# A change to a kernel

A Trainium2 kernel in raw Bass. Each change is traced through the code before it is run; then its result is given, and at the end why.

## The inputs

The reference program's inputs, by name, type and shape:

~~~text
x: float32 [32, 64, 128]
ctx_768: float32 [32, 64, 96]
L0_xattn_Wq: float32 [128, 1024]
L0_xattn_Wk: float32 [96, 1024]
L0_xattn_Wv: float32 [96, 1024]
L0_xattn_Wo: float32 [1024, 128]
L0_xattn_bo: float32 [128]
L0_ffn_Wg: float32 [128, 16]
L0_ffn_bg: float32 [16]
L0_ffn_W1: float32 [16, 128, 512]
L0_ffn_b1: float32 [16, 512]
L0_ffn_W2: float32 [16, 512, 128]
L0_ffn_b2: float32 [16, 128]
L1_xattn_Wq: float32 [128, 128]
L1_xattn_Wk: float32 [128, 96]
L1_xattn_Wv: float32 [128, 96]
L1_xattn_Wo: float32 [128, 128]
L1_xattn_bo: float32 [128]
L1_ffn_Wqkv: float32 [6, 128, 3072]
L1_ffn_q_scale: float32 [6, 64]
L1_ffn_k_scale: float32 [6, 64]
L1_ffn_Wo: float32 [6, 1024, 128]
L1_ffn_ln_g: float32 [6, 128]
L1_ffn_ln_b: float32 [6, 128]
L1_ffn_W1: float32 [6, 128, 682]
L1_ffn_b1: float32 [6, 682]
L1_ffn_W2: float32 [6, 341, 128]
L1_ffn_b2: float32 [6, 128]
~~~

## The kernel

This version passes the check below. Parts that the changes do not touch are left out, as marked.

~~~python
from contextlib import ExitStack
import numpy as np
import concourse.bass as bass
from concourse import mybir
F32 = mybir.dt.float32
BF16 = mybir.dt.bfloat16
I32 = mybir.dt.int32
ALU = mybir.AluOpType
ACT = mybir.ActivationFunctionType
AX_X = mybir.AxisListType.X
P = 128
D = 128
BATCH, SEQ = 32, 64
TILES = BATCH * SEQ // P
CTX_D = 96
HEADS, HEAD_D = 16, 64
INNER = HEADS * HEAD_D
PAIRS = HEADS // 2
XHEADS, XHEAD_D = 4, 32
EXPERTS, HIDDEN = 16, 512
CAP = BATCH * SEQ // EXPERTS
SLOTS = EXPERTS * CAP
DEPTH = 6
WINDOW = 32
FF = D * 4 * 2 // 3
FF_CHUNKS = 3
GROUP = 4
LN_EPS = 1e-5
NORM_FLOOR = 1e-24
LN_SHIFT = 17
MASKED = -1e30
C_IDENT, C_SHIFT, C_TRI, C_ONES, C_MASK = 0, 128, 256, 384, 512
C_ROPE, C_EXPERT, C_END = 576, 832, 848
# ... lines 34 to 36 left out
    def __init__(self, sem, value):
        self.sem, self.value = sem, value
class Queue:
    def __init__(self, counts):
        self.steps, self.waited, self.counts = [], {}, counts
    def wait(self, *marks):
        for m in marks:
            if isinstance(m, (list, tuple)):
                self.wait(*m)
            elif m is not None and self.waited.get(m.sem, 0) < m.value:
                self.waited[m.sem] = m.value
                self.steps.append((None, m.sem, m.value))
    def do(self, instruction, sem=None, by=1):
        self.steps.append((instruction, sem, by))
        if sem is None:
            return None
        self.counts[sem] = self.counts.get(sem, 0) + by
        return Mark(sem, self.counts[sem])
    def play(self, engine, sems):
        for instruction, sem, value in self.steps:
            if instruction is None:
                engine.wait_ge(sems[sem], value)
            elif sem is None:
                instruction(engine)
            else:
                instruction(engine).then_inc(sems[sem], value)
class Ring:
    def __init__(self, buffers):
        self.buffers, self.free, self.turn = buffers, [[] for _ in buffers], -1
    def take(self):
        self.turn = (self.turn + 1) % len(self.buffers)
        free, self.free[self.turn] = self.free[self.turn], None
        assert free is not None, "a buffer is taken before its last use is written down"
        return self.turn, self.buffers[self.turn], free
    def done(self, n, *marks):
        self.free[n] = list(marks)
def build(nc, t, out):
    counts = {}
    pe, act, dve, pool, sp = (Queue(counts) for _ in range(5))
    ctx = ExitStack()
    with ctx:
        def sb(name, shape, dt=F32):
            return ctx.enter_context(nc.sbuf_tensor(name, shape, dt))
        x = sb("x", [P, TILES, D])
        x_in = sb("x_in", [P, TILES, D])
        ctx_t = sb("ctx_t", [CTX_D, BATCH * SEQ])
        const = sb("const", [P, C_END])
        cols = sb("cols", [P, B_END])
        rows = sb("rows", [1, R_END])
        scales = sb("scales", [P, 2, DEPTH, HEAD_D])
        rope = sb("rope", [P, DEPTH, 4, HEAD_D])
        ff_bias = sb("ff_bias", [P, DEPTH, D])
        tri_b = sb("tri_b", [P, P], BF16)
        ones_b = sb("ones_b", [P, P], BF16)
        w_in = [sb(f"w_in{n}", [P, 3 * INNER]) for n in range(2)]
        w_out = [sb(f"w_out{n}", [P, PAIRS, D]) for n in range(2)]
        w_ff1 = [sb(f"w_ff1{n}", [P, 2 * FF_CHUNKS, P]) for n in range(2)]
        w_ff2 = [sb(f"w_ff2{n}", [P, FF_CHUNKS, D]) for n in range(2)]
        wx = sb("wx", [P, 4, D])
        wg = sb("wg", [D, EXPERTS])
        def ring(name, n, shape, dt=F32):
            return Ring([sb(f"{name}{i}", shape, dt) for i in range(n)])
        r_stat = ring("stat", 8, [P, 12])
        r_xn = ring("xn", 4, [P, D])
        r_xt = ring("xt", 5, [P, P])
        r_raw = ring("raw", 2, [P, INNER])
        r_sq = ring("sq", 2, [P, INNER])
        r_cos = ring("cos", 4, [P, INNER])
        r_sin = ring("sin", 2, [P, INNER])
        r_norm = ring("norm", 2, [P, 3, 2, HEADS])
        wide_rings = {
            "q": ring("qt", 1, [P, PAIRS, P]), "k": ring("kt", 1, [P, PAIRS, P]), "v": ring("v", 4, [P, INNER]),
            "p": ring("p", 2, [P, INNER]), "pt": ring("pt", 1, [P, INNER]), "ot": ring("ot", 1, [P, PAIRS, P])}
        narrow_rings = {
            "q": ring("xqt", 2, [P, 1, P]), "k": ring("xkt", 2, [P, 1, P]), "v": ring("xv", 3, [P, D]),
            "p": ring("xp", 2, [P, 2 * P]), "pt": ring("xpt", 1, [P, 2 * P]), "ot": ring("xot", 1, [P, 1, P])}
        rings_of = {"A": wide_rings, "L": wide_rings, "X": narrow_rings}
        r_soft = ring("soft", 5, [P, 3 * HEADS])
        r_ffx = ring("ffx", 1, [P, GROUP * P])
        r_gate = ring("gate", 2, [P, GROUP * P])
        r_hid = ring("hid", 1, [P, FF_CHUNKS, GROUP * P])
        r_big = Ring([ctx.enter_context(nc.psum_tensor(f"big{i}", [P, 1024], F32)) for i in range(3)])
        r_small = Ring([ctx.enter_context(nc.psum_tensor(f"small{i}", [P, 512], F32)) for i in range(2)])
        ident = const[:, C_IDENT:C_IDENT + P]
        shift = const[:, C_SHIFT:C_SHIFT + P]
        ones_row = const[0:1, C_ONES:C_ONES + P]
        m_const = sp.do(lambda e: e.dma_start(const[:, :], t["const"]), "const_loaded", 16)
        x_loaded = []
        x_d = t["x"].rearrange("(t p) d -> p t d", p=P)
        for q in range(4):
            a, b = 4 * q, 4 * q + 4
            x_loaded += 4 * [sp.do(lambda e, a=a, b=b: e.dma_start(x[:, a:b, :], x_d[:, a:b, :]),
                                   f"x_loaded{q}", 16)]
        for n, name in enumerate(("wq", "wk", "wv")):
            k = D if n == 0 else CTX_D
            m_wa = sp.do(lambda e, n=n, k=k, name=name: e.dma_start(
                w_in[1][0:k, n * INNER:(n + 1) * INNER], t[name]), "first_weights", 16)
        m_wa = sp.do(lambda e: e.dma_start(
            w_out[1][:, :, :], t["wo"].rearrange("(j p) n -> p j n", p=P)), "first_weights", 16)
        m_ctx = sp.do(lambda e: e.dma_start(ctx_t[:, :], t["ctx_t"]), "context_loaded", 16)
        for dst, src in ((cols[:, :], t["cols"]), (rows[:, :], t["rows"]), (wx[:, :, :], t["wx"]),
                         (wg[:, :], t["wg"]), (scales[:, :, :, :], t["scales"].to_broadcast([P, 2, DEPTH, HEAD_D])),
                         (ff_bias[:, :, :], t["ff_bias"].to_broadcast([P, DEPTH, D]))):
            m_param = sp.do(lambda e, dst=dst, src=src: e.dma_start(dst, src), "parameters_loaded", 16)
        layer_free = [[], []]
        layer_loaded = {}
        def load_layer(n):
            b = n % 2
            sp.wait(layer_free[b])
            sem = f"layer_weights{b}"
            sp.do(lambda e: e.dma_start(w_in[b][:, :], t["wqkv"][n]), sem, 16)
            sp.do(lambda e: e.dma_start(w_out[b][:, :, :], t["lwo"][n].rearrange("(j p) n -> p j n", p=P)), sem, 16)
            sp.do(lambda e: e.dma_start(w_ff1[b][:, :, :], t["ff1"][n]), sem, 16)
            layer_loaded[n] = sp.do(lambda e: e.dma_start(
                w_ff2[b][:, :, :], t["ff2"][n].rearrange("(c p) n -> p c n", p=P)), sem, 16)
        load_layer(0)
        dve.wait(m_const)
        for dst, at, n in ((tri_b, C_TRI, P), (ones_b, C_ONES, P)):
            m_bf = dve.do(lambda e, dst=dst, at=at, n=n: e.tensor_copy(dst[:, :], const[:, at:at + n]), "bf16_constants")
        pool.wait(m_const, m_param)
        for n in range(DEPTH):
            for s in range(2):
                base = const[:, C_ROPE + 2 * s * HEAD_D:C_ROPE + 2 * (s + 1) * HEAD_D]
                m_rope = pool.do(lambda e, n=n, s=s, base=base: e.tensor_tensor(
                    rope[:, n, 2 * s, :], base[:, 0:HEAD_D], scales[:, s, n, :], ALU.mult), "rope_tables")
                half = HEAD_D // 2
                for h in range(2):
                    m_rope = pool.do(lambda e, n=n, s=s, base=base, h=h: e.tensor_tensor(
                        rope[:, n, 2 * s + 1, h * half:(h + 1) * half],
                        base[:, HEAD_D + h * half:HEAD_D + (h + 1) * half],
                        scales[:, s, n, (1 - h) * half:(2 - h) * half], ALU.mult), "rope_tables")
        x_ready = list(x_loaded)
        x_read = [[] for _ in range(TILES)]
        exp_tables = lambda: act.do(lambda e: e.preload_act_table_set("natural_log_exp_and_others"))
        exp_tables()
        def norm_factors(src, mark):
            sn, st, sfree = r_stat.take()
            dve.wait(mark, sfree)
            m = dve.do(lambda e: e.bn_stats(st[:, 0:6], src), "norm_stats")
            dve.wait(m)
            m = dve.do(lambda e: e.bn_aggr(st[:, 6:8], st[:, 0:6]), "norm_stats")
            act.wait(m)
            m = act.do(lambda e: e.activation(st[:, 8:9], st[:, 7:8], ACT.Ln, bias=st[:, 9:10]), "log")
            act.wait(m)
            m = act.do(lambda e: e.activation(st[:, 8:9], st[:, 8:9], ACT.Exp, scale=-0.5), "inverse_root")
            return sn, st, m
        def layer_norm(src, factors, place=None):
            sn, st, m = factors
            n, xn, free = r_xn.take() if place is None else (None, None, None)
            dve.wait(m, free)
            dst = xn[:, :] if place is None else place
            m = dve.do(lambda e: e.tensor_scalar(dst, src, st[:, 6:7], st[:, 8:9], ALU.subtract, ALU.mult),
                       "normalized")
            r_stat.done(sn, m)
            return n, xn, m
# ... lines 192 to 197 left out
        def transposed(src, mark):
            ps_n, ps, ps_free = r_small.take()
            pe.wait(mark, ps_free, m_const)
            m_read = pe.do(lambda e: e.transpose(ps[:, 0:P], src, ident), "tile_turned")
            n, xt, free = r_xt.take()
            act.wait(m_read, free)
            m = act.do(lambda e: e.activation(xt[:, :], ps[:, 0:P], ACT.Copy), "tile_copied")
            r_small.done(ps_n, m)
            return n, xt, m, m_read
        def evacuate(ps_n, ps, width, ring_to, mark, sem):
            n, dst, free = ring_to.take()
            flat = dst[:, :] if len(dst.shape) == 2 else dst[:, :, :].rearrange("p a b -> p (a b)")
            act.wait(mark, free)
            m = act.do(lambda e: e.activation(flat[:, 0:width], ps[:, 0:width], ACT.Copy), sem)
            r_big.done(ps_n, m)
            return n, dst, m
        def input_factors(s):
            i = s["tile"]
            s["factors"] = norm_factors(x[:, i, :], x_ready[i])
        def input_turn(s):
            n, xn, m = layer_norm(x[:, s["tile"], :], s["factors"])
            s["xt_n"], s["xt"], s["xt_m"], m_read = transposed(xn[:, :], m)
            r_xn.done(n, m_read)
        def input_layer(s):
            i = s["tile"]
            ps_n, ps, ps_free = r_small.take()
            pe.wait(x_ready[i], ps_free)
            pe.do(lambda e: e.matmul(ps[0:64, 0:P], x[:, i, 0:64], ident, start=True, stop=True))
            m = pe.do(lambda e: e.matmul(ps[64:128, 0:P], x[:, i, 64:128], shift, start=True, stop=True),
                      "shifted")
            x_read[i] = [m]
            n, xt, free = r_xt.take()
            act.wait(m, free)
            m = act.do(lambda e: e.activation(xt[:, :], ps[:, 0:P], ACT.Copy), "tile_copied")
            r_small.done(ps_n, m)
            s["xt_n"], s["xt"], s["xt_m"] = n, xt, m
        def project_cross(s, which):
            i, first = s["tile"], s["kind"] == "A"
            n_out = PAIRS if first else 1
            ps_n, ps, free = r_big.take()
            pe.wait(free, s["xt_m"], m_ctx, m_wa if first else m_param)
            if which == "q":
                rhs, k = s["xt"][:, :], D
            else:
                rhs, k = ctx_t[:, i * P:(i + 1) * P], CTX_D
            off = 0 if which == "q" else INNER
            for j in range(n_out):
                lhs = w_in[1][0:k, off + j * P:off + (j + 1) * P] if first else wx[0:k, 0 if which == "q" else 1, :]
                m = pe.do(lambda e, j=j, lhs=lhs: e.matmul(ps[:, j * P:(j + 1) * P], lhs, rhs, start=True, stop=True),
                          "cross_projected" if j == n_out - 1 else None)
            if which == "q":
                r_xt.done(s["xt_n"], m)
            s[which + "_n"], s[which], s[which + "_m"] = evacuate(
                ps_n, ps, n_out * P, rings_of[s["kind"]][which], m, which + "_ready")
        def project_cross_v(s):
            i, first = s["tile"], s["kind"] == "A"
            ps_n, ps, free = r_big.take()
            pe.wait(free, m_ctx, m_wa if first else m_param)
            lhs = ctx_t[:, i * P:(i + 1) * P]
            if first:
                for c in range(2):
                    m = pe.do(lambda e, c=c: e.matmul(ps[:, c * 512:(c + 1) * 512], lhs,
                                                      w_in[1][0:CTX_D, 2 * INNER + c * 512:2 * INNER + (c + 1) * 512],
                                                      start=True, stop=True), "v_projected" if c else None)
            else:
                m = pe.do(lambda e: e.matmul(ps[:, 0:D], lhs, wx[0:CTX_D, 2, :], start=True, stop=True), "v_projected")
            s["v_n"], s["v"], s["v_m"] = evacuate(ps_n, ps, INNER if first else D, rings_of[s["kind"]]["v"], m, "v_ready")
        def project_layer(s, which):
            b, col = s["layer"] % 2, {"q": 0, "k": 1, "v": 2}[which]
            ps_n, ps, free = r_big.take()
            pe.wait(free, s["xt_m"], layer_loaded[s["layer"]])
            for c in range(2):
                at = col * INNER + c * 512
                m = pe.do(lambda e, c=c, at=at: e.matmul(ps[:, c * 512:(c + 1) * 512], s["xt"][:, :],
                                                         w_in[b][:, at:at + 512], start=True, stop=True),
                          "rows_projected" if c else None)
            if which == "v":
                r_xt.done(s["xt_n"], m)
                s["v_n"], s["v"], s["v_m"] = evacuate(ps_n, ps, INNER, wide_rings["v"], m, "v_ready")
                return
            s[which + "_raw"] = evacuate(ps_n, ps, INNER, r_raw, m, "rows_raw")
        def rotate(s, which):
            col = "qk".index(which)
# ... lines 281 to 297 left out
        def square(s, which):
            raw_n, raw, raw_m, m_sin = s[which + "_raw"]
            sq_n, sq, sq_free = r_sq.take()
            act.wait(raw_m, sq_free)
            m = act.do(lambda e: e.activation(sq[:, :], raw[:, :], ACT.Square), "squared")
            r_raw.done(raw_n, m_sin, m)
            s[which + "_sq"] = (sq_n, sq, m)
        def sum_squares(s, which):
            sq_n, sq, m_sq = s[which + "_sq"]
            col = "qk".index(which)
            if col == 0:
                s["norm"] = r_norm.take()
            nm, n_free = s["norm"][1:]
            dve.wait(n_free, m_sq)
            s["norm_m"] = dve.do(lambda e: e.tensor_reduce(
                nm[:, 0, col, :], sq[:, :].rearrange("p (h d) -> p h d", d=HEAD_D), AX_X, ALU.add), "norm_summed")
            r_sq.done(sq_n, s["norm_m"])
        def inverse_norms(s):
            nm, m = s["norm"][1], s["norm_m"]
            dve.wait(m)
            m = dve.do(lambda e: e.tensor_scalar(nm[:, 0, :, :], nm[:, 0, :, :], NORM_FLOOR, None, ALU.max),
                       "norm_summed")
            act.wait(m)
            m = act.do(lambda e: e.activation(nm[:, 1, :, :], nm[:, 0, :, :], ACT.Ln, scale=2.0 ** LN_SHIFT), "log")
            act.wait(m)
            s["norm_m"] = act.do(lambda e: e.activation(nm[:, 2, :, :], nm[:, 1, :, :], ACT.Exp,
                                                        bias=floor_shift[:, :], scale=-0.5), "inverse_root")
        def scale_rows(s, which):
            c_n, cs, m_add = s[which + "_rows"]
            n_n, nm, _ = s["norm"]
            col = "qk".index(which)
            heads = lambda ap: ap.rearrange("p (h d) -> p h d", d=HEAD_D)
            pool.wait(m_add, s["norm_m"])
            m = pool.do(lambda e: e.tensor_tensor(
                heads(cs[:, :]), heads(cs[:, :]),
                nm[:, 2, col, :, None].to_broadcast([P, HEADS, HEAD_D]), ALU.mult), "rows_ready")
            if col == 1:
                r_norm.done(n_n, m)
            s[which + "_rows"][2] = m
        def turn(s, which):
            c_n, cs, m_rows = s[which + "_rows"]
            ps_n, ps, free = r_big.take()
            pe.wait(free, m_rows)
            for j in range(PAIRS):
                m = pe.do(lambda e, j=j: e.transpose(ps[:, j * P:(j + 1) * P], cs[:, j * P:(j + 1) * P], ident),
                          "rows_turned" if j == PAIRS - 1 else None)
            r_cos.done(c_n, m)
            s[which + "_n"], s[which], s[which + "_m"] = evacuate(
                ps_n, ps, INNER, wide_rings[which], m, which + "_ready")
        def scores(s):
            wide = s["kind"] != "X"
            pairs, hd = (PAIRS, HEAD_D) if wide else (XHEADS // 2, XHEAD_D)
            width, groups = pairs * P, pairs * 2
            masked = s["kind"] == "L"
            rings = rings_of[s["kind"]]
            step = P if wide else 512
            ps_n, ps, free = r_big.take()
            pe.wait(free, s["q_m"], s["k_m"])
            qt, kt = s["q"], s["k"]
            for n in range(pairs):
                for b in range(2):
                    for h in range(2):
                        j = (n + h * (pairs // 2)) % pairs if wide else n
                        if wide:
                            lo, jj = h * hd, j
                        else:
                            lo, jj = (2 * j + h) * hd, 0
                        last = n == pairs - 1 and b == 1 and h == 1
                        m = pe.do(lambda e, j=j, b=b, h=h, lo=lo, jj=jj: e.matmul(
                            ps[h * 64:h * 64 + 64, j * step + b * SEQ:j * step + (b + 1) * SEQ],
                            qt[lo:lo + hd, jj, b * SEQ:(b + 1) * SEQ], kt[lo:lo + hd, jj, b * SEQ:(b + 1) * SEQ],
                            start=True, stop=True), "scored" if last else None)
            rings["q"].done(s["q_n"], m)
            rings["k"].done(s["k_n"], m)
            scale = {"A": HEAD_D ** -0.5, "X": XHEAD_D ** -0.5, "L": 8.0}[s["kind"]]
            grouped = lambda ap: ap[:, 0:width].rearrange("p (g k) -> p g k", k=SEQ)
            p_n, p, p_free = rings["p"].take()
            t_n, sm, t_free = r_soft.take()
            score = ps[:, :].rearrange("p (j c) -> p j c", c=step)[:, 0:pairs, 0:P].rearrange(
                "p j (b k) -> p j b k", k=SEQ)
            by_pair = lambda ap: ap.rearrange("p (j b) -> p j b", b=2)
            dve.wait(m, t_free, p_free)
            if masked:
                out = p[:, 0:width].rearrange("p (j b k) -> p j b k", b=2, k=SEQ)
                m = dve.do(lambda e, score=score: e.tensor_tensor(
                    out, score, const[:, None, None, C_MASK:C_MASK + SEQ].to_broadcast([P, pairs, 2, SEQ]), ALU.add),
                    "masked")
                r_big.done(ps_n, m)
                score = out
                dve.wait(m)
            m = dve.do(lambda e: e.tensor_reduce(by_pair(sm[:, 0:groups]), score, AX_X, ALU.max), "row_max")
            dve.wait(m)
            m = dve.do(lambda e: e.tensor_tensor(
                p[:, 0:width].rearrange("p (j b k) -> p j b k", b=2, k=SEQ), score,
                by_pair(sm[:, 0:groups])[:, :, :, None].to_broadcast([P, pairs, 2, SEQ]), ALU.subtract),
                "max_subtracted")
            if not masked:
                r_big.done(ps_n, m)
            s["soft"] = (p_n, p, t_n, sm, m, width, groups, scale)
        def exponentials(s):
            p_n, p, t_n, sm, m, width, groups, scale = s["soft"]
            act.wait(m)
            s["exp_m"] = act.do(lambda e: e.activation(p[:, 0:width], p[:, 0:width], ACT.Exp, scale=scale),
                                "exponentials")
# ... lines 402 to 415 left out
        def turn_probabilities(s):
            p_n, p, width = s["soft"][0], s["soft"][1], s["soft"][5]
            rings = rings_of[s["kind"]]
            ps_n, ps, free = r_big.take()
            pe.wait(free, s["p_m"])
            for j in range(width // P):
                m = pe.do(lambda e, j=j: e.transpose(ps[:, j * P:(j + 1) * P], p[:, j * P:(j + 1) * P], ident),
                          "probabilities_turned" if j == width // P - 1 else None)
            rings["p"].done(p_n, m)
            s["pt_n"], s["pt"], s["pt_m"] = evacuate(ps_n, ps, width, rings["pt"], m, "pt_ready")
        def weigh(s):
            wide = s["kind"] != "X"
            pairs, hd = (PAIRS, HEAD_D) if wide else (XHEADS // 2, XHEAD_D)
            pt, v = s["pt"], s["v"]
            ps_n, ps, free = r_big.take()
            pe.wait(free, s["pt_m"], s["v_m"])
            for n in range(pairs):
                for h in range(2):
                    for b in range(2):
                        j = n
                        head = 2 * j + h
                        lo, at = (h * hd, b * 512 + j * SEQ) if wide else (head * hd, b * 512)
                        last = n == pairs - 1 and h == 1 and b == 1
                        m = pe.do(lambda e, j=j, b=b, h=h, head=head, lo=lo, at=at: e.matmul(
                            ps[lo:lo + hd, at:at + SEQ],
                            v[b * SEQ:(b + 1) * SEQ, head * hd:(head + 1) * hd],
                            pt[b * SEQ:(b + 1) * SEQ, j * P + h * SEQ:j * P + (h + 1) * SEQ],
                            start=True, stop=True), "weighed" if last else None)
            rings = rings_of[s["kind"]]
            rings["pt"].done(s["pt_n"], m)
            rings["v"].done(s["v_n"], m)
            n_out = PAIRS if wide else 1
            s["o_n"], o, free = rings["ot"].take()
            s["o"] = o
            act.wait(m, free)
            s["o_m"] = act.do(lambda e: e.activation(
                o[:, 0:n_out, :].rearrange("p j (b q) -> p b j q", q=SEQ), ps[:, :].rearrange("p (b j q) -> p b j q", b=2, q=SEQ)[:, :, 0:n_out, :], ACT.Copy),
                "heads_ready")
            r_big.done(ps_n, s["o_m"])
        def output(s):
            i, kind = s["tile"], s["kind"]
            o = s["o"]
            ps_n, ps, free = r_small.take()
            pe.wait(free, s["o_m"], m_const, m_param)
            if kind != "L":
                at = R_BO0 if kind == "A" else R_BO1
                pe.do(lambda e: e.matmul(ps[:, 0:D], ones_row, rows[:, at:at + D], start=True, stop=False))
            n_in = 1 if kind == "X" else PAIRS
            for j in range(n_in):
                w = {"A": lambda j: w_out[1][:, j, :], "X": lambda j: wx[:, 3, :],
                     "L": lambda j: w_out[s["layer"] % 2][:, j, :]}[kind](j)
                m = pe.do(lambda e, j=j, w=w: e.matmul(ps[:, 0:D], o[:, j, :], w, start=(j == 0 and kind == "L"),
                                                       stop=(j == n_in - 1)), "output_projected" if j == n_in - 1 else None)
            rings_of[kind]["ot"].done(s["o_n"], m)
            dve.wait(m, x_read[i], x_ready[i])
            x_ready[i] = dve.do(lambda e: e.tensor_tensor(x[:, i, :], x[:, i, :], ps[:, 0:D], ALU.add), "x_updated")
            r_small.done(ps_n, x_ready[i])
            if kind == "X":
                dve.wait(x_ready[i])
                s["kept"] = dve.do(lambda e: e.tensor_copy(x_in[:, i, :], x[:, i, :]), "x_kept")
                s["factors"] = norm_factors(x[:, i, :], x_ready[i])
            s["done"] = m
        def enter_layers(s):
            i = s["tile"]
            dve.wait(s["kept"])
            x_ready[i] = layer_norm(x[:, i, :], s["factors"], place=x[:, i, :])[2]
        def ff_input(s):
            i = s["tile"]
            ps_n, ps, free = r_small.take()
            pe.wait(x_ready[i], free)
# ... lines 486 to 491 left out
            r_small.done(ps_n, m1)
            pool.wait(m2, x_read[i], m_param)
            s["biased"] = pool.do(lambda e: e.tensor_tensor(
                x[:, i, :], x[:, i, :], ff_bias[:, s["layer"], :], ALU.add), "bias_added")
            s["xs"] = (n, xs, norm_factors(xs[:, :], m2))
        def ff_norm(s):
            n, xs, factors = s["xs"]
            xn_n, xn, m = layer_norm(xs[:, :], factors)
            r_xs.done(n, m)
            s["xn"] = (xn_n, xn, m)
        def ff_turn(s):
# ... lines 503 to 508 left out
            if k == 0:
                g["fx_n"], g["fx"], g["fx_free"] = r_ffx.take()
            act.wait(m, g["fx_free"], m_param)
            fx = g["fx"]
            g["fx_m"] = act.do(lambda e: e.activation(
# ... lines 514 to 516 left out
        def ff_hidden(s):
# ... lines 518 to 543 left out
            r_ffx.done(g["fx_n"], m)
        def ff_output(s):
            layer, i, g = s["layer"], s["tile"], s["group"]
            k, hid = i % GROUP, g["h"]
# ... lines 548 to 556 left out
            if k == GROUP - 1:
                r_hid.done(g["h_n"], m)
            if i == TILES - 1 and layer + 2 < DEPTH:
                layer_free[layer % 2] = [m]
                load_layer(layer + 2)
            if layer == DEPTH - 1:
                pool.wait(x_ready[i])
                m = pool.do(lambda e: e.tensor_tensor(x_in[:, i, :], x_in[:, i, :], x[:, i, :], ALU.add),
                            "result_ready")
                sp.wait(m)
                s["stored"] = sp.do(lambda e: e.dma_start(out[i * P:(i + 1) * P, :], x_in[:, i, :]), "stored", 16)
        r_xs = ring("xs", 2, [P, D])
        logits = sb("logits", [P, TILES, EXPERTS])
        work = ring("route_work", 2, [P, EXPERTS])
        onehot_b = sb("onehot_b", [P, TILES, EXPERTS], BF16)
        chosen_b = sb("chosen_b", [P, TILES, EXPERTS], BF16)
        top = sb("top", [P, 8, TILES])
        slot = sb("slot", [P, 2, TILES], I32)
        r_b2 = ring("moe_b2", 4, [1, D])
        zeros_n, zeros_buf, _ = r_hid.take()
        zeros = zeros_buf[:, 0:2, :].rearrange("p a b -> p (a b)")
        dispatched = t["dispatched"]
        answers = t["answers"]
        m_z = pool.do(lambda e: e.memset(zeros, 0.0), "zeros")
        sp.wait(m_z)
        d_v = dispatched.rearrange("(h p s) d -> h p (s d)", h=2, p=P)
        for h in range(2):
            m_clear = sp.do(lambda e, h=h: e.dma_start(d_v[h], zeros), "dispatch_cleared", 16)
        m_zero_row = sp.do(lambda e: e.dma_start(answers[SLOTS:SLOTS + 1, :], zeros_buf[0:1, 0, 0:D]), "zero_row", 16)
        r_hid.done(zeros_n, m_clear, m_zero_row)
        expert_w = {}
        def load_expert(e_id):
            n1, both, free1 = r_cos.take()
            n2, b2, free2 = r_b2.take()
            w1, w2 = both[:, 0:HIDDEN], both[:, HIDDEN:].rearrange("p (c d) -> p c d", d=D)
            sp.wait(free1, free2)
            sem = f"expert_weights{n1}"
            sp.do(lambda e: e.dma_start(w1, t["mw1"][e_id]), sem, 16)
            sp.do(lambda e: e.dma_start(b2[:, :], t["mb2"][e_id:e_id + 1, :]), sem, 16)
            m = sp.do(lambda e: e.dma_start(w2, t["mw2"][e_id].rearrange("(c p) d -> p c d", p=P)), sem, 16)
            expert_w[e_id] = (n1, w1, w2, n2, b2, m)
        for e_id in range(4):
            load_expert(e_id)
        def route_factors(s):
            i = s["tile"]
            s["factors"] = norm_factors(x[:, i, :], x_ready[i])
        def route_turn(s):
            i = s["tile"]
            s["kept"] = layer_norm(x[:, i, :], s["factors"], place=x_in[:, i, :])[2]
            s["rt_n"], s["rt"], s["rt_m"], _ = transposed(x_in[:, i, :], s["kept"])
        def route_logits(s):
            i = s["tile"]
            ps_n, ps, free = r_small.take()
            pe.wait(s["rt_m"], free, m_param)
            pe.do(lambda e: e.matmul(ps[:, 0:EXPERTS], s["rt"][:, :], wg[:, :], start=True, stop=False))
            m = pe.do(lambda e: e.matmul(ps[:, 0:EXPERTS], ones_row, rows[:, R_BG:R_BG + EXPERTS],
                                         start=False, stop=True), "logits_ready")
            r_xt.done(s["rt_n"], m)
            dve.wait(m)
            s["logits"] = dve.do(lambda e: e.tensor_copy(logits[:, i, :], ps[:, 0:EXPERTS]), "logits_copied")
            r_small.done(ps_n, s["logits"])
        def chain(fn, *marks):
            dve.wait(*marks)
            m = dve.do(fn, "routing")
            dve.wait(m)
            return m
# ... lines 623 to 637 left out
        def route_count(s):
            i = s["tile"]
            s["count_n"], ps, free = r_small.take()
            s["count"] = ps
            pe.wait(s["choice"], free, m_bf)
            pe.do(lambda e: e.matmul(ps[:, 0:EXPERTS], tri_b[:, :], onehot_b[:, i, :], start=True, stop=False))
            s["count_m"] = pe.do(lambda e: e.matmul(ps[:, 0:EXPERTS], ones_b[:, :], chosen_b[:, i, :],
                                                    start=False, stop=True), "earlier_counted")
# ... lines 646 to 667 left out
        dve.wait(m_chosen)
        def gates(tiles):
            whole = [P, TILES, EXPERTS]
            m = chain(lambda e: e.tensor_tensor(logits[:, :, :], logits[:, :, :],
                                                top[:, 0, :, None].to_broadcast(whole), ALU.subtract))
            act.wait(m)
            m = act.do(lambda e: e.activation(logits[:, :, :], logits[:, :, :], ACT.Exp), "gate_exponentials")
            chain(lambda e: e.tensor_reduce(top[:, 1, :], logits[:, :, :], AX_X, ALU.add), m)
            chain(lambda e: e.reciprocal(top[:, 2, :], top[:, 1, :]))
        QUARTER = EXPERTS // 4
        tokens, replies = [], []
        by_expert = lambda ap: ap.rearrange("(e p) d -> p e d", p=P)
        def load_tokens(tiles):
            sp.wait(tiles[-1]["dispatched"])
            for h in range(2):
                tokens.append(r_raw.take())
                replies.append(r_sin.take())
                for q in range(2):
                    first = (2 * h + q) * QUARTER
                    sp.wait(tokens[h][2])
                    m = sp.do(lambda e, h=h, q=q, first=first: e.dma_start(
                        tokens[h][1][:, q * QUARTER * D:(q + 1) * QUARTER * D].rearrange("p (e d) -> p e d", d=D),
                        by_expert(dispatched[first * CAP:(first + QUARTER) * CAP, :])), f"tokens_loaded{2 * h + q}", 16)
                    for s in experts[first:first + QUARTER]:
                        s["tokens_m"] = m
        def expert_turn(s):
            h, k = divmod(s["expert"], EXPERTS // 2)
            n, buf, _ = tokens[h]
            s["xt_n"], s["xt"], s["xt_m"], m = transposed(buf[:, k * D:(k + 1) * D], s["tokens_m"])
            if k == EXPERTS // 2 - 1:
                r_raw.done(n, m)
        def expert_hidden(s):
            w1, xt = expert_w[s["expert"]][1], s["xt"]
            ps_n, ps, free = r_big.take()
            pe.wait(free, s["xt_m"], expert_w[s["expert"]][5])
            for c in range(HIDDEN // P):
                m = pe.do(lambda e, c=c: e.matmul(
                    ps[:, c * P:(c + 1) * P], w1[:, c * P:(c + 1) * P], xt[:, :], start=True, stop=True),
                    "expert_hidden" if c == HIDDEN // P - 1 else None)
            r_xt.done(s["xt_n"], m)
            s["h_n"], hb, h_free = r_sq.take()
            s["h"] = hb
            act.wait(m, h_free, m_param)
            for c in range(HIDDEN // P):
                at = B_MOE1 + s["expert"] * (HIDDEN // P) + c
                m = act.do(lambda e, c=c, at=at: e.activation(
                    hb[:, c * P:(c + 1) * P], ps[:, c * P:(c + 1) * P], ACT.Relu, bias=cols[:, at:at + 1]),
                    "expert_relu")
            r_big.done(ps_n, m)
            s["h_m"] = m
        def expert_output(s):
            n1, _, w2, n2, b2, _ = expert_w[s["expert"]]
            hb = s["h"]
            ps_n, ps, free = r_small.take()
            pe.wait(free, s["h_m"])
            pe.do(lambda e: e.matmul(ps[:, 0:D], ones_row, b2[:, :], start=True, stop=False))
            for c in range(HIDDEN // P):
                m = pe.do(lambda e, c=c: e.matmul(
                    ps[:, 0:D], hb[:, c * P:(c + 1) * P], w2[:, c, :], start=False, stop=(c == HIDDEN // P - 1)),
                    "expert_output" if c == HIDDEN // P - 1 else None)
            r_b2.done(n2, m)
            r_cos.done(n1, m)
            r_sq.done(s["h_n"], m)
            h, k = divmod(s["expert"], EXPERTS // 2)
            n, y, y_free = replies[h]
            dve.wait(m, y_free)
            m = dve.do(lambda e: e.tensor_copy(y[:, k * D:(k + 1) * D], ps[:, 0:D]), "answer_copied")
            r_small.done(ps_n, m)
            if k % QUARTER == QUARTER - 1:
                first, at = s["expert"] + 1 - QUARTER, (k + 1 - QUARTER) * D
                act.wait(m)
                m = act.do(lambda e: e.dma_start(
                    by_expert(answers[first * CAP:(first + QUARTER) * CAP, :]),
                    y[:, at:at + QUARTER * D].rearrange("p (e d) -> p e d", d=D)), "answers_stored", 16)
                if k == EXPERTS // 2 - 1:
                    r_sin.done(n, m)
                answered.append(m)
            if s["expert"] + 4 < EXPERTS:
                load_expert(s["expert"] + 4)
        answered = []
        def fetch_answers(tiles):
            pool.wait(tiles[-1]["dispatched"], tiles[-1]["slot"], answered[-1], m_zero_row)
            for s in tiles:
                i = s["tile"]
                s["back"] = pool.do(lambda e, i=i: e.indirect_dma_start(
                    out=x_in[:, i, :], out_offset=None, in_=answers,
                    in_offset=bass.IndirectOffsetOnAxis(ap=slot[:, 1, i:i + 1], axis=0),
                    bounds_check=SLOTS, oob_is_err=False), f"answer_fetched{i}", 16)
        def add_answer(s):
            i = s["tile"]
            dve.wait(s["back"])
            x_ready[i] = dve.do(lambda e: e.scalar_tensor_tensor(
                out=x[:, i, :], in0=x_in[:, i, :], scalar=top[:, 2, i:i + 1], in1=x[:, i, :],
                op0=ALU.mult, op1=ALU.add), "x_updated")
        def run(stages):
            for step in range(max(len(items) + lag for _, items, lag in stages)):
                for stage, items, lag in stages:
                    if 0 <= step - lag < len(items):
                        stage(items[step - lag])
        project = lambda which: lambda s: (project_layer if s["kind"] == "L" else project_cross)(s, which)
        turn_of = lambda which: lambda s: turn(s, which)
        first = [{"kind": "A", "tile": i} for i in range(TILES)]
        run([
            (scores, first, 2),
            (route_logits, first, 5),
            (turn_probabilities, first, 3),
            (project("k"), first, 1),
            (route_choice, first, 5),
            (exponentials, first, 2),
            (input_factors, first, 0),
            (weigh, first, 3),
            (project("q"), first, 1),
            (normalize, first, 2),
            (route_factors, first, 4),
            (project_cross_v, first, 1),
            (input_turn, first, 0),
            (route_turn, first, 4),
            (route_count, first, 5),
            (route_slot, first, 5),
            (output, first, 3),
        ])
        layer_free[1] = [first[-1]["done"]]
        experts = [{"expert": n} for n in range(EXPERTS)]
        load_tokens(first)
        gates(first)
        run([
            (expert_turn, experts, 0),
            (expert_hidden, experts, 1),
            (expert_output, experts, 2),
        ])
        fetch_answers(first)
        load_layer(1)
        second = [{"kind": "X", "tile": i, "back": first[i]["back"]} for i in range(TILES)]
        groups = [[{} for _ in range(TILES // GROUP)] for _ in range(DEPTH)]
        layers = [{"kind": "L", "layer": n, "tile": i, "group": groups[n][i // GROUP]}
                  for n in range(DEPTH) for i in range(TILES)]
        start = 6
        of = lambda stage, which: lambda s: stage(s, which)
        run([
            (scores, layers, start + 2),
            (turn_probabilities, layers, start + 3),
            (add_answer, second, 0),
            (input_factors, second, 0),
            (scores, second, 3),
            (project("q"), layers, start),
            (ff_input, layers, start + 4),
            (exponentials, layers, start + 2),
            (exponentials, second, 3),
            (of(rotate, "q"), layers, start),
            (turn_probabilities, second, 4),
            (project("k"), layers, start),
            (normalize, layers, start + 2),
            (normalize, second, 3),
            (of(rotate, "k"), layers, start),
            (ff_norm, layers, start + 4),
            (of(square, "q"), layers, start),
            (weigh, layers, start + 3),
            (ff_hidden, layers, start + 5),
            (weigh, second, 4),
            (project("k"), second, 2),
            (project_cross_v, second, 2),
            (project("q"), second, 2),
            (project("v"), layers, start),
            (output, second, 4),
            (of(square, "k"), layers, start),
            (of(sum_squares, "q"), layers, start),
            (ff_output, layers, start + 8),
            (turn_of("q"), layers, start + 1),
            (turn_of("k"), layers, start + 1),
            (of(sum_squares, "k"), layers, start),
            (ff_turn, layers, start + 4),
            (inverse_norms, layers, start),
            (of(scale_rows, "q"), layers, start),
            (of(scale_rows, "k"), layers, start),
            (enter_layers, second, 4),
            (output, layers, start + 3),
            (input_turn, second, 1),
            (input_layer, layers, start - 1),
        ])
        sp.wait(layers[-1]["stored"])
        sems = {name: ctx.enter_context(nc.semaphore(name)) for name in counts}
        block = ctx.enter_context(nc.Block())
        @block.sync
        def _(e):
            sp.play(e, sems)
        @block.scalar
        def _(e):
            act.play(e, sems)
        @block.gpsimd
        def _(e):
            pool.play(e, sems)
        @block.vector
        def _(e):
            dve.play(e, sems)
        @block.tensor
        def _(e):
            pe.play(e, sems)
def shape_constants():
# ... lines 866 to 874 left out
    half = np.arange(0, HEAD_D, 2, dtype=f)
# ... lines 876 to 882 left out
    for s, sc in enumerate((scale, f(1.0) / scale)):
        block = np.concatenate([cos * sc, cos * sc, -sin * sc, sin * sc], 1)
        c[:, C_ROPE + 2 * s * HEAD_D:C_ROPE + 2 * (s + 1) * HEAD_D] = np.tile(block, (2, 1))
    c[:, C_EXPERT:C_EXPERT + EXPERTS] = np.arange(EXPERTS)
    return c
def kernel(**inputs):
# ... lines 889 to 902 left out
    wx = np.zeros((P, 4, D), np.float32)
# ... lines 904 to 920 left out
    t = {name: nc.dram_tensor(name + "_dram", a.shape, mybir.dt.from_np(a.dtype), kind="ExternalInput").ap()
         for name, a in arrays.items()}
    t["dispatched"] = nc.dram_tensor("dispatched", [SLOTS, D], F32, kind="Internal").ap()
    t["answers"] = nc.dram_tensor("answers", [SLOTS + 1, D], F32, kind="Internal").ap()
    out = nc.dram_tensor("out_dram", [BATCH * SEQ, D], F32, kind="ExternalOutput").ap()
# ... lines 926 to 929 left out
~~~

## The check

Each version is built for the chip and then run in the instruction-level simulator with its race detector on. The run must end, and the outputs must be finite and agree with the reference within bounds. A version can fail by a data race, a semaphore race, a deadlock, NaN or inf, wrong values, a read of memory that it has not written, or a refusal by the build. The simulator fills memory that was never written with NaN and refuses most reads of bytes that still belong to an earlier tile. The race detector takes semaphore waits and drains, with what follows from them, as order. Queue order serves between TensorE's matmuls and transposes, except in the row-tile case below; on another engine it does not order a compute instruction's write after an earlier compute instruction's read, whatever the distance. It also counts as data races, when nothing orders them, two engines on one PSUM bank and 32-partition quadrant, reads included; two matmuls from different row tiles of one tiling mode into one bank and quadrant; and two Pool instructions in which different Q7 cores both read or both write the same 16 partitions, the cores being counted from each operand's start partition. A wait on an engine's compute instruction covers its earlier compute instructions. Most reads of SBUF or PSUM bytes last written under another tensor's name are refused, padding included.

## Change 1, to the kernel above

~~~diff
--- before.py
+++ after.py
@@ -108,9 +108,11 @@
             "q": ring("qt", 1, [P, PAIRS, P]), "k": ring("kt", 1, [P, PAIRS, P]), "v": ring("v", 4, [P, INNER]),
             "p": ring("p", 2, [P, INNER]), "pt": ring("pt", 1, [P, INNER]), "ot": ring("ot", 1, [P, PAIRS, P])}
         narrow_rings = {
-            "q": ring("xqt", 2, [P, 1, P]), "k": ring("xkt", 2, [P, 1, P]), "v": ring("xv", 3, [P, D]),
+            "q": ring("xqt", 2, [P, 1, P]),
             "p": ring("xp", 2, [P, 2 * P]), "pt": ring("xpt", 1, [P, 2 * P]), "ot": ring("xot", 1, [P, 1, P])}
         rings_of = {"A": wide_rings, "L": wide_rings, "X": narrow_rings}
+        xk_all = sb("xk_all", [P, 1, BATCH * SEQ])
+        xv_all = sb("xv_all", [P, TILES * D])
         r_soft = ring("soft", 5, [P, 3 * HEADS])
         r_ffx = ring("ffx", 1, [P, GROUP * P])
         r_gate = ring("gate", 2, [P, GROUP * P])
@@ -120,24 +122,31 @@
         ident = const[:, C_IDENT:C_IDENT + P]
         shift = const[:, C_SHIFT:C_SHIFT + P]
         ones_row = const[0:1, C_ONES:C_ONES + P]
+        x_d = t["x"].rearrange("(t p) d -> p t d", p=P)
+        x_loaded = []
+        def load_x(q):
+            a, b = q * TILES // 4, (q + 1) * TILES // 4
+            m = sp.do(lambda e: e.dma_start(x[:, a:b, :], x_d[:, a:b, :]), f"x_loaded{q}", 16)
+            x_loaded.extend((b - a) * [m])
+        def load_first(queue, n, name):
+            k = D if n == 0 else CTX_D
+            return queue.do(lambda e: e.dma_start(w_in[1][0:k, n * INNER:(n + 1) * INNER], t[name]),
+                            f"first_{name}_loaded", 16)
+        m_wk = load_first(act, 1, "wk")
+        m_ctx = act.do(lambda e: e.dma_start(ctx_t[:, :], t["ctx_t"]), "context_loaded", 16)
+        load_x(0)
         m_const = sp.do(lambda e: e.dma_start(const[:, :], t["const"]), "const_loaded", 16)
-        x_loaded = []
-        x_d = t["x"].rearrange("(t p) d -> p t d", p=P)
-        for q in range(4):
-            a, b = 4 * q, 4 * q + 4
-            x_loaded += 4 * [sp.do(lambda e, a=a, b=b: e.dma_start(x[:, a:b, :], x_d[:, a:b, :]),
-                                   f"x_loaded{q}", 16)]
-        for n, name in enumerate(("wq", "wk", "wv")):
-            k = D if n == 0 else CTX_D
-            m_wa = sp.do(lambda e, n=n, k=k, name=name: e.dma_start(
-                w_in[1][0:k, n * INNER:(n + 1) * INNER], t[name]), "first_weights", 16)
-        m_wa = sp.do(lambda e: e.dma_start(
-            w_out[1][:, :, :], t["wo"].rearrange("(j p) n -> p j n", p=P)), "first_weights", 16)
-        m_ctx = sp.do(lambda e: e.dma_start(ctx_t[:, :], t["ctx_t"]), "context_loaded", 16)
+        m_wq = load_first(sp, 0, "wq")
+        m_wv = load_first(sp, 2, "wv")
+        load_x(1)
+        m_wo = sp.do(lambda e: e.dma_start(
+            w_out[1][:, :, :], t["wo"].rearrange("(j p) n -> p j n", p=P)), "first_wo_loaded", 16)
         for dst, src in ((cols[:, :], t["cols"]), (rows[:, :], t["rows"]), (wx[:, :, :], t["wx"]),
                          (wg[:, :], t["wg"]), (scales[:, :, :, :], t["scales"].to_broadcast([P, 2, DEPTH, HEAD_D])),
                          (ff_bias[:, :, :], t["ff_bias"].to_broadcast([P, DEPTH, D]))):
             m_param = sp.do(lambda e, dst=dst, src=src: e.dma_start(dst, src), "parameters_loaded", 16)
+        load_x(2)
+        load_x(3)
         layer_free = [[], []]
         layer_loaded = {}
         def load_layer(n):
@@ -235,14 +244,14 @@
             i, first = s["tile"], s["kind"] == "A"
             n_out = PAIRS if first else 1
             ps_n, ps, free = r_big.take()
-            pe.wait(free, s["xt_m"], m_ctx, m_wa if first else m_param)
             if which == "q":
-                rhs, k = s["xt"][:, :], D
+                rhs, k, off = s["xt"][:, :], D, 0
+                pe.wait(free, s["xt_m"], m_wq if first else m_param)
             else:
-                rhs, k = ctx_t[:, i * P:(i + 1) * P], CTX_D
-            off = 0 if which == "q" else INNER
+                rhs, k, off = ctx_t[:, i * P:(i + 1) * P], CTX_D, INNER
+                pe.wait(free, m_ctx, m_wk)
             for j in range(n_out):
-                lhs = w_in[1][0:k, off + j * P:off + (j + 1) * P] if first else wx[0:k, 0 if which == "q" else 1, :]
+                lhs = w_in[1][0:k, off + j * P:off + (j + 1) * P] if first else wx[:, 0, :]
                 m = pe.do(lambda e, j=j, lhs=lhs: e.matmul(ps[:, j * P:(j + 1) * P], lhs, rhs, start=True, stop=True),
                           "cross_projected" if j == n_out - 1 else None)
             if which == "q":
@@ -250,18 +259,38 @@
             s[which + "_n"], s[which], s[which + "_m"] = evacuate(
                 ps_n, ps, n_out * P, rings_of[s["kind"]][which], m, which + "_ready")
         def project_cross_v(s):
-            i, first = s["tile"], s["kind"] == "A"
+            i = s["tile"]
             ps_n, ps, free = r_big.take()
-            pe.wait(free, m_ctx, m_wa if first else m_param)
-            lhs = ctx_t[:, i * P:(i + 1) * P]
-            if first:
+            pe.wait(free, m_ctx, m_wv)
+            for c in range(2):
+                m = pe.do(lambda e, c=c: e.matmul(ps[:, c * 512:(c + 1) * 512], ctx_t[:, i * P:(i + 1) * P],
+                                                  w_in[1][0:CTX_D, 2 * INNER + c * 512:2 * INNER + (c + 1) * 512],
+                                                  start=True, stop=True), "v_projected" if c else None)
+            s["v_n"], s["v"], s["v_m"] = evacuate(ps_n, ps, INNER, wide_rings["v"], m, "v_ready")
+        def second_keys_and_values(tiles, half, which):
+            ps_n, ps, free = r_big.take()
+            pe.wait(free, m_ctx, m_param)
+            if which == "k":
+                dst = xk_all[:, 0, half * 1024:(half + 1) * 1024]
                 for c in range(2):
-                    m = pe.do(lambda e, c=c: e.matmul(ps[:, c * 512:(c + 1) * 512], lhs,
-                                                      w_in[1][0:CTX_D, 2 * INNER + c * 512:2 * INNER + (c + 1) * 512],
-                                                      start=True, stop=True), "v_projected" if c else None)
+                    at = half * 1024 + c * 512
+                    m = pe.do(lambda e, c=c, at=at: e.matmul(ps[:, c * 512:(c + 1) * 512], wx[0:CTX_D, 1, :],
+                                                             ctx_t[:, at:at + 512], start=True, stop=True),
+                              "second_projected" if c else None)
             else:
-                m = pe.do(lambda e: e.matmul(ps[:, 0:D], lhs, wx[0:CTX_D, 2, :], start=True, stop=True), "v_projected")
-            s["v_n"], s["v"], s["v_m"] = evacuate(ps_n, ps, INNER if first else D, rings_of[s["kind"]]["v"], m, "v_ready")
+                dst = xv_all[:, half * 1024:(half + 1) * 1024]
+                for c in range(TILES // 2):
+                    at = half * 1024 + c * P
+                    m = pe.do(lambda e, c=c, at=at: e.matmul(ps[:, c * D:(c + 1) * D], ctx_t[:, at:at + P],
+                                                             wx[0:CTX_D, 2, :], start=True, stop=True),
+                              "second_projected" if c == TILES // 2 - 1 else None)
+            act.wait(m)
+            m = act.do(lambda e: e.activation(dst, ps[:, :], ACT.Copy), "second_" + which)
+            r_big.done(ps_n, m)
+            for s in tiles[half * TILES // 2:(half + 1) * TILES // 2]:
+                i = s["tile"]
+                s[which] = xk_all[:, :, i * P:(i + 1) * P] if which == "k" else xv_all[:, i * D:(i + 1) * D]
+                s[which + "_m"] = m
         def project_layer(s, which):
             b, col = s["layer"] % 2, {"q": 0, "k": 1, "v": 2}[which]
             ps_n, ps, free = r_big.take()
@@ -368,7 +397,8 @@
                             qt[lo:lo + hd, jj, b * SEQ:(b + 1) * SEQ], kt[lo:lo + hd, jj, b * SEQ:(b + 1) * SEQ],
                             start=True, stop=True), "scored" if last else None)
             rings["q"].done(s["q_n"], m)
-            rings["k"].done(s["k_n"], m)
+            if wide:
+                rings["k"].done(s["k_n"], m)
             scale = {"A": HEAD_D ** -0.5, "X": XHEAD_D ** -0.5, "L": 8.0}[s["kind"]]
             grouped = lambda ap: ap[:, 0:width].rearrange("p (g k) -> p g k", k=SEQ)
             p_n, p, p_free = rings["p"].take()
@@ -443,7 +473,8 @@
                             start=True, stop=True), "weighed" if last else None)
             rings = rings_of[s["kind"]]
             rings["pt"].done(s["pt_n"], m)
-            rings["v"].done(s["v_n"], m)
+            if wide:
+                rings["v"].done(s["v_n"], m)
             n_out = PAIRS if wide else 1
             s["o_n"], o, free = rings["ot"].take()
             s["o"] = o
@@ -456,7 +487,7 @@
             i, kind = s["tile"], s["kind"]
             o = s["o"]
             ps_n, ps, free = r_small.take()
-            pe.wait(free, s["o_m"], m_const, m_param)
+            pe.wait(free, s["o_m"], m_const, m_param, m_wo)
             if kind != "L":
                 at = R_BO0 if kind == "A" else R_BO1
                 pe.do(lambda e: e.matmul(ps[:, 0:D], ones_row, rows[:, at:at + D], start=True, stop=False))
@@ -572,7 +603,8 @@
         chosen_b = sb("chosen_b", [P, TILES, EXPERTS], BF16)
         top = sb("top", [P, 8, TILES])
         slot = sb("slot", [P, 2, TILES], I32)
-        r_b2 = ring("moe_b2", 4, [1, D])
+        ffx_n, ffx_buf, _ = r_ffx.take()
+        r_b2 = Ring([ffx_buf[0:1, n * D:(n + 1) * D] for n in range(4)])
         zeros_n, zeros_buf, _ = r_hid.take()
         zeros = zeros_buf[:, 0:2, :].rearrange("p a b -> p (a b)")
         dispatched = t["dispatched"]
@@ -725,6 +757,7 @@
                 m = pe.do(lambda e, c=c: e.matmul(
                     ps[:, 0:D], hb[:, c * P:(c + 1) * P], w2[:, c, :], start=False, stop=(c == HIDDEN // P - 1)),
                     "expert_output" if c == HIDDEN // P - 1 else None)
+            s["output_m"] = m
             r_b2.done(n2, m)
             r_cos.done(n1, m)
             r_sq.done(s["h_n"], m)
@@ -745,9 +778,9 @@
             if s["expert"] + 4 < EXPERTS:
                 load_expert(s["expert"] + 4)
         answered = []
-        def fetch_answers(tiles):
+        def fetch_answers(tiles, takers):
             pool.wait(tiles[-1]["dispatched"], tiles[-1]["slot"], answered[-1], m_zero_row)
-            for s in tiles:
+            for s in takers:
                 i = s["tile"]
                 s["back"] = pool.do(lambda e, i=i: e.indirect_dma_start(
                     out=x_in[:, i, :], out_offset=None, in_=answers,
@@ -790,14 +823,19 @@
         experts = [{"expert": n} for n in range(EXPERTS)]
         load_tokens(first)
         gates(first)
+        second = [{"kind": "X", "tile": i} for i in range(TILES)]
+        for part in range(2):
+            second_keys_and_values(second, part, "k")
         run([
             (expert_turn, experts, 0),
             (expert_hidden, experts, 1),
             (expert_output, experts, 2),
         ])
-        fetch_answers(first)
+        r_ffx.done(ffx_n, experts[-1]["output_m"])
+        fetch_answers(first, second)
+        for part in range(2):
+            second_keys_and_values(second, part, "v")
         load_layer(1)
-        second = [{"kind": "X", "tile": i, "back": first[i]["back"]} for i in range(TILES)]
         groups = [[{} for _ in range(TILES // GROUP)] for _ in range(DEPTH)]
         layers = [{"kind": "L", "layer": n, "tile": i, "group": groups[n][i // GROUP]}
                   for n in range(DEPTH) for i in range(TILES)]
@@ -824,14 +862,12 @@
             (weigh, layers, start + 3),
             (ff_hidden, layers, start + 5),
             (weigh, second, 4),
-            (project("k"), second, 2),
-            (project_cross_v, second, 2),
             (project("q"), second, 2),
             (project("v"), layers, start),
             (output, second, 4),
             (of(square, "k"), layers, start),
+            (ff_output, layers, start + 8),
             (of(sum_squares, "q"), layers, start),
-            (ff_output, layers, start + 8),
             (turn_of("q"), layers, start + 1),
             (turn_of("k"), layers, start + 1),
             (of(sum_squares, "k"), layers, start),
~~~

### Trace

1. The hunks, in order:
   - Rings `xkt` and `xv` go. `xk_all` [P,1,2048] and `xv_all` [P,2048] come in.
   - Startup loads are reordered. `wk` and `ctx_t` move to the ACT queue, and each first weight gets its own semaphore.
   - `project_cross` waits `m_wq` or `m_wk`, and `project_cross_v` serves kind A only.
   - `second_keys_and_values` is new. It uses `r_big` and semaphores `second_projected`, `second_k` and `second_v`.
   - `scores` and `weigh` release k and v only if wide. `output` also waits `m_wo`.
   - `r_b2` becomes four row slices of the `ffx` buffer, released by `output_m`.
   - `fetch_answers` writes `back` on the second list.
   - The X stages for k and v leave the last run, and `ff_output` moves ahead of `sum_squares` q.

2. Space per partition, in bytes.
   - Fixed tensors: x, x_in and ctx_t 24576; const 3392; scales 3072; rope 6144; ff_bias 3072; tri_b and ones_b 512; w_in 24576; w_out 8192; w_ff1 6144; w_ff2 3072; wx 2048; wg 64. Sum 84864.
   - Rings stat 384, xn 2048, xt 2560, raw 8192, sq 8192, cos 16384, sin 8192, norm 768: 46720, running 131584.
   - Wide rings 40960, running 172544. Narrow rings left (1024+2048+1024+512) 4608, running 177152. New tensors 16384, running 193536.
   - soft 960, ffx 2048, gate 4096, hid 6144: running 206784. xs 1024, logits 1024, work 128, one-hot pair 1024, top 512, slot 128: running 210624.
   - `cols`, `rows` and `floor_shift` have unprinted widths. The printed uses give rows at least 272 floats (1088) and cols at least 64 floats (256), giving 211968. Usable space is about 208 KiB, or 212992, per the Trainium skill's SBUF page. About 1 KB is left for the rest of cols. Feed-forward bias columns of 36 or a little more cost roughly 150 to 200. It fits on the printed lines, with a residual risk. Keeping `moe_b2` (2048) would have exceeded the limit, so the alias matters.

3. Startup. Does `x_ready` keep its order? `load_x(0)` to `load_x(3)` run in index order, each with a=4q and b=4q+4, and extend by four marks: 16 marks. The lambda captures per-call locals. `x_ready = list(x_loaded)` comes after all four. Closed.

4. First weights. Readers are k (`pe.wait(free, m_ctx, m_wk)`), q (`s["xt_m"], m_wq`), v (`m_ctx, m_wv`) and output (`m_wo`). Each semaphore has one DMA and a full value of 16, so no partial count of two DMAs can satisfy a wait. `ctx_t` is waited on as `context_loaded` 16. `const` is waited on in `transposed` and `output`. The ACT queue's two DMAs need no earlier wait, as nothing else touches those bytes before them.

5. Overwrite of w_in[1] and w_out[1] by `load_layer(1)`. It waits `first[-1]["done"]`, the tile 15 output matmul on PE. PE passed all four weight marks before that, and earlier PE reads are covered. The new K/V matmuls read `wx` and `ctx_t`, not w_in. Closed.

6. `second_keys_and_values`, "k". Half 0: c=0 writes ps[:,0:512] from ctx_t columns 0:512, and c=1 writes 512:1024. Each fits one 2 KiB bank. Half 1, c=1 reads columns 1536:2048. The stationary operand is [96,128] and the moving [96,512], so contraction matches. The result is K transposed, in the old tile layout. Tile 9 gets xk_all[:, :, 1152:1280], shape [128,1,128], and `kt[lo:lo+hd, 0, ...]` with lo in 0, 32, 64, 96 is in range.

7. "v". Half 1, c=7: ctx_t columns 1920:2048 go to ps columns 896:1024 and on to xv_all 1920:2048, which is tile 15. Does the repeated `start=True` in one bank damage earlier columns? The flag clears only bits, not data, per the Trainium skill's PSUM page, and no group accumulates again. `weigh` reads v[b*64:..., head*32:...] inside 128 columns. Closed.

8. Ordering of those bytes. PE waits `free, m_ctx, m_param`, so wx is loaded. ACT waits the last matmul, and `r_big.done(ps_n, m)` names the ACT read. The destinations have no earlier user. Readers wait `s["k_m"]` and `s["v_m"]`, values 1 or 2 of semaphores that only ACT increments. Both are set on all 16 second dicts before the last run. `k_n` and `v_n` of X are no longer used, by the `if wide` guards. The buffer is taken and released in place, so the Ring assertion holds.

9. PSUM rotation shifts by the removed and added `r_big` takes. Could two engines meet in a bank? Every take hands its `free` to `pe.wait`, whichever slot it is. X scores place pair j in bank j and h in separate 64-partition halves, so different row tiles do not share a quadrant. Closed.

10. `r_b2` alias. Slot 3 is ffx_buf[0:1, 384:512], the end of 512 columns. Loading expert 4 into slot 0 waits `free1, free2`, the output matmuls of expert 0. The b2 DMA is the second of three on `expert_weights{n1}`, and PE waits the third's total of 48 per load, so all have landed. The tensor name is the same for writer and reader.

11. Return to the feed-forward. `ff_turn` takes `r_ffx` after `r_ffx.done(ffx_n, experts[-1]["output_m"])`. Its ACT write waits `g["fx_free"]`, the PE mark of expert 15. PE had waited every b2 load and earlier reads are covered, so both write-after-write and write-after-read are ordered. `zeros` uses hid, not ffx. The take before the first run meets an empty free list, and no stage there takes `r_ffx`.

12. `fetch_answers(first, second)`. Waits still come from `first[-1]`, `answered[-1]` and the zero row. The loop uses tile i for the slot column and semaphore. `add_answer` reads `s["back"]` on second items, now set there directly. The order of x_in's earlier readers is unchanged.

13. Moving `ff_output` before `sum_squares` q. It still follows `ff_hidden` in the list: the group of tiles 0..3 is made when tile 3 runs at lag 5, step 8, which is the step where tile 0's `ff_output` runs. `sum_squares` takes no PSUM and touches only norm and sq. The left-out `ff_output` lines are not guessed at. DVE order changes, but printed waits name explicit marks.

14. Deadlock. Every `wait` names a mark already created by a `do`, so generation order is a valid execution order for all queues. The moved stage and the new DMAs keep this. Each new semaphore has one incrementing queue.

15. Removed waits. The X k/v block took with it PE waits on `m_ctx` and `m_param` and on `free`, plus ACT waits on `xkt`/`xv` frees. X q still waits `m_param` and `xt_m`, X scores wait both operands, and `output` waits its own. No printed read relied on the removed ones.

16. Weighing: no fault found. The riskiest new access is the reuse of ffx for b2, closed by `r_ffx.done(ffx_n, experts[-1]["output_m"])` with the full-count wait in `expert_hidden`. The remaining doubt is the narrow SBUF margin. The forecast is a pass.

Verdict before the run: it passes the check (chance of passing: 88 in 100).

### Result

The version passed the check.

## Why change 1 passed

A near version read memory that it had not written, or went out of bounds:

~~~text
RuntimeError: Attempt to read data for sbuf tensor rope (id: 13) accessed memory that's partially uninitialized
~~~

From that version to this one:

~~~diff
--- before.py
+++ after.py
@@ -825,6 +825,6 @@
         gates(first)
         second = [{"kind": "X", "tile": i} for i in range(TILES)]
-        for half in range(2):
-            second_keys_and_values(second, half, "k")
+        for part in range(2):
+            second_keys_and_values(second, part, "k")
         run([
             (expert_turn, experts, 0),
@@ -834,6 +834,6 @@
         r_ffx.done(ffx_n, experts[-1]["output_m"])
         fetch_answers(first, second)
-        for half in range(2):
-            second_keys_and_values(second, half, "v")
+        for part in range(2):
+            second_keys_and_values(second, part, "v")
         load_layer(1)
         groups = [[{} for _ in range(TILES // GROUP)] for _ in range(DEPTH)]
~~~

Rule, from the code (Python closures): `build` queues lambdas and `play` calls them at the end, so a free name has its last value then.

The rope-table lambdas bind `n`, `s`, `base` and `h`, but read `half` from `build`, where `half = HEAD_D // 2` gives 32. Nothing printed in `build` rebinds it, because the new loops say `for part in range(2):`. The parameter `half` of `second_keys_and_values` is local to that function and harmless. So the Pool instructions write `rope[:, n, 2 * s + 1, h * half:(h + 1) * half]` as columns 0:32 and 32:64, all 64.

The near version differs only in `for half in range(2):`, twice. Each loop leaves `half` at 1 in `build`. When played, the Pool lambdas write columns 0:1 and 1:2, leaving 62 of 64 columns unwritten in every odd rope table. The message names `rope` as "partially uninitialized". The reader is likely in `rotate`, whose lines are left out. The fault thus comes from a loop variable far below the instruction it changes.

The buffer changes hold for other reasons: K/V readers wait `second_k` and `second_v`, and the `ffx` slices return only after expert 15's `output_m`.

On a chip. No chip run of this version is shown, and a pass in the simulator leaves that open.

The trace in hindsight. The forecast was right, but no step met the place that broke the near version. Step 3 checked late binding for `load_x` only; the loop names around `second_keys_and_values` were never compared with `half` in the rope lambdas.

Step 16 is false: "The riskiest new access is the reuse of ffx for b2". It is the loop name in `build`, which lambdas would read at play time if it were `half`.

Step 13 is false as absolute counts: "at lag 5, step 8". With `start = 6`, `ff_hidden` has lag 11 and tile 3 runs at step 14, as does tile 0's `ff_output` at lag 14. It also leans on the left-out `ff_hidden` and `ff_output`.

Step 2's sums recount correctly; the pass settles its SBUF doubt.

To carry over. When a change adds a loop or name in a function that queues lambdas for later play, check every earlier queued lambda for that name as a free variable, and work out the slice with its last value.
